# Start-up of the grouped convolution: conv-weight loads, tap selection and the first sample group's phase split rearranged across SP, ScalarE, VectorE and TensorE

A Trainium2 kernel in raw Bass, reviewed for correctness before it was run.

## The reference

~~~python
import numpy as np
import jax
import jax.numpy as jnp
def _softmax(x, axis=-1):
    return jax.nn.softmax(x, axis=axis)
def _gelu(x):
    return jax.nn.gelu(x, approximate=True)
def _silu(x):
    return jax.nn.silu(x)
def _sigmoid(x):
    return jax.nn.sigmoid(x)
def _layernorm(x, axis=-1, eps=1e-05):
    m = jnp.mean(x, axis=axis, keepdims=True)
    v = jnp.var(x, axis=axis, keepdims=True)
    return (x - m) / jnp.sqrt(v + eps)
def _scatter_add(tgt, idx, src, axis=0):
    return tgt.at[idx].add(src)
def _segment_sum(src, seg, n):
    return jax.ops.segment_sum(src, seg, n)
kernel_name = 'mk_adaln_ffn_d2_seqx_r8_b57a33'
def setup_inputs(seed: int=0):
    np.random.seed(seed)
    _w = jnp.asarray
    def _rec_inputs():
        import jax
        import jax.numpy as jnp
        _rk = jax.random.key(seed)
        x = -0.000125 + 0.9999 * jax.random.normal(jax.random.fold_in(_rk, 1), (128, 32, 512), jnp.float32)
        _lenS = 32 - jax.random.randint(jax.random.fold_in(_rk, 7), (128,), 0, max(1, 32 // 4) + 1, jnp.int32)
        _lenS2 = 32 - jax.random.randint(jax.random.fold_in(_rk, 8), (128,), 0, max(1, 32 // 4) + 1, jnp.int32)
        cond_128 = 0.0061147 + 1.02565 * jax.random.normal(jax.random.fold_in(_rk, 11), (128, 128), jnp.float32)
        fside_S_0 = -0.022604 + 0.987366 * jax.random.normal(jax.random.fold_in(_rk, 12), (32,), jnp.float32)
        return (x, cond_128, fside_S_0)
    x, cond_128, fside_S_0 = _rec_inputs()
    def _L0_cond_setup():
        import jax, jax.numpy as jnp
        import numpy as np
        from jax import lax
        N, C_IN, L = (32, 32, 512)
        C_OUT, K, GROUPS = (32, 9, 4)
        C_DIM, PAD, STRIDE = (128, 4, 1)
        key = jax.random.key(seed)
        k1, k2, k3, k4, k5 = jax.random.split(key, 5)
        x = jax.random.normal(k1, (N, C_IN, L), dtype=jnp.float32)
        c = jax.random.normal(k2, (N, C_DIM), dtype=jnp.float32)
        weight = jax.random.normal(k3, (C_OUT, C_IN // GROUPS, K), dtype=jnp.float32)
        c_weight = jax.random.normal(k4, (C_OUT, C_DIM), dtype=jnp.float32)
        bias = jax.random.normal(k5, (C_OUT,), dtype=jnp.float32)
        return {'x': x, 'c': c, 'weight': weight, 'c_weight': c_weight, 'bias': bias}
    _L0_cond_all = _L0_cond_setup()
    _L0_cond_in = {k: v for k, v in _L0_cond_all.items() if k in ('weight', 'c_weight')}
    del _L0_cond_all
    def _L0_ffn_setup():
        import jax, jax.numpy as jnp
        import numpy as np
        TOP_K = 2
        key = jax.random.key(seed)
        k0, k1, k2 = jax.random.split(key, 3)
        B, S, D, H, E = (4, 256, 512, 512, 8)
        sc = 1.0 / np.sqrt(D).astype(np.float32)
        x = jax.random.normal(k0, (B, S, D), dtype=jnp.float32)
        W_gate = jax.random.normal(k1, (D, E), dtype=jnp.float32) * sc
        b_gate = jnp.zeros((E,), dtype=jnp.float32)
        W_e = jax.random.normal(k2, (E, D, H), dtype=jnp.float32) * sc
        b_e = jnp.zeros((E, H), dtype=jnp.float32)
        return {'x': x, 'W_gate': W_gate, 'b_gate': b_gate, 'W_e': W_e, 'b_e': b_e}
    _L0_ffn_all = _L0_ffn_setup()
    _L0_ffn_in = {k: v for k, v in _L0_ffn_all.items() if k in ('W_gate', 'b_gate', 'W_e', 'b_e')}
    del _L0_ffn_all
    def _L1_cond_setup():
        import jax, jax.numpy as jnp
        import numpy as np
        K = 8
        T = 1.0
        D_EMBD = 128
        IN_C = 32
        OUT_C = 32
        BS = 32
        H = 512
        HID = 128
        key = jax.random.key(seed)
        ks = jax.random.split(key, 10)
        s = lambda fan_in: 1.0 / np.sqrt(fan_in)
        return {'x': jax.random.normal(ks[0], (BS, IN_C, H), dtype=jnp.float32), 'embedding': jax.random.normal(ks[1], (BS, D_EMBD), dtype=jnp.float32), 'W0': jax.random.normal(ks[2], (D_EMBD, HID), dtype=jnp.float32) * s(D_EMBD), 'b0': jnp.zeros((HID,), dtype=jnp.float32), 'W1': jax.random.normal(ks[3], (HID, HID), dtype=jnp.float32) * s(HID), 'b1': jnp.zeros((HID,), dtype=jnp.float32), 'W2': jax.random.normal(ks[4], (HID, K), dtype=jnp.float32) * s(HID), 'b2': jnp.zeros((K,), dtype=jnp.float32), 'weight': jax.random.normal(ks[5], (K, OUT_C, IN_C, 1), dtype=jnp.float32) * s(IN_C), 'bias_k': jax.random.normal(ks[6], (K, OUT_C), dtype=jnp.float32) * 0.1}
    _L1_cond_all = _L1_cond_setup()
    _L1_cond_in = {k: v for k, v in _L1_cond_all.items() if k in ('W0', 'b0', 'W1', 'b1', 'W2', 'b2', 'weight', 'bias_k')}
    del _L1_cond_all
    def _L1_ffn_setup():
        import jax, jax.numpy as jnp
        import numpy as np
        B, S, IN, OUT = (4, 256, 512, 512)
        PACK = 8
        def _dequant(qweight, scales, zeros):
            qw = jax.lax.bitcast_convert_type(qweight, jnp.uint32)
            shifts = jnp.arange(PACK, dtype=jnp.uint32) * jnp.uint32(4)
            nib = qw[:, None, :] >> shifts[None, :, None] & jnp.uint32(15)
            q = nib.reshape(-1, qw.shape[1]).astype(jnp.float32)
            return scales[:, 0][None, :] * q - zeros[:, 0][None, :]
        key = jax.random.key(seed)
        k1, k2, k3, k4, k5 = jax.random.split(key, 5)
        x = jax.random.normal(k1, (B, S, IN), dtype=jnp.float32)
        qweight = jax.random.randint(k2, (IN // PACK, OUT), 0, 2147483647, dtype=jnp.int32)
        scales = jax.random.uniform(k3, (OUT, 1), dtype=jnp.float32, minval=0.005, maxval=0.02)
        zeros = jax.random.uniform(k4, (OUT, 1), dtype=jnp.float32, minval=0.0, maxval=0.15)
        bias = jax.random.normal(k5, (OUT,), dtype=jnp.float32) * 0.02
        return {'x': x, 'qweight': qweight, 'scales': scales, 'zeros': zeros, 'bias': bias}
    _L1_ffn_all = _L1_ffn_setup()
    _L1_ffn_in = {k: v for k, v in _L1_ffn_all.items() if k in ('qweight', 'scales', 'zeros', 'bias')}
    del _L1_ffn_all
    return {'x': x, 'cond_128': cond_128, 'fside_S_0': fside_S_0, 'L0_cond_weight': _L0_cond_in['weight'], 'L0_cond_c_weight': _L0_cond_in['c_weight'], 'L0_ffn_W_gate': _L0_ffn_in['W_gate'], 'L0_ffn_b_gate': _L0_ffn_in['b_gate'], 'L0_ffn_W_e': _L0_ffn_in['W_e'], 'L0_ffn_b_e': _L0_ffn_in['b_e'], 'L1_cond_W0': _L1_cond_in['W0'], 'L1_cond_b0': _L1_cond_in['b0'], 'L1_cond_W1': _L1_cond_in['W1'], 'L1_cond_b1': _L1_cond_in['b1'], 'L1_cond_W2': _L1_cond_in['W2'], 'L1_cond_b2': _L1_cond_in['b2'], 'L1_cond_weight': _L1_cond_in['weight'], 'L1_cond_bias_k': _L1_cond_in['bias_k'], 'L1_ffn_qweight': _L1_ffn_in['qweight'], 'L1_ffn_scales': _L1_ffn_in['scales'], 'L1_ffn_zeros': _L1_ffn_in['zeros'], 'L1_ffn_bias': _L1_ffn_in['bias']}
def reference(x, cond_128, fside_S_0, L0_cond_weight, L0_cond_c_weight, L0_ffn_W_gate, L0_ffn_b_gate, L0_ffn_W_e, L0_ffn_b_e, L1_cond_W0, L1_cond_b0, L1_cond_W1, L1_cond_b1, L1_cond_W2, L1_cond_b2, L1_cond_weight, L1_cond_bias_k, L1_ffn_qweight, L1_ffn_scales, L1_ffn_zeros, L1_ffn_bias):
    import jax
    import jax.numpy as jnp
    def _L0_cond_ref(x, c, weight, c_weight, bias):
        import jax, jax.numpy as jnp
        import numpy as np
        from jax import lax
        N, C_IN, L = (32, 32, 512)
        C_OUT, K, GROUPS = (32, 9, 4)
        C_DIM, PAD, STRIDE = (128, 4, 1)
        out = lax.conv_general_dilated(x, weight, window_strides=(STRIDE,), padding=[(PAD, PAD)], dimension_numbers=('NCH', 'OIH', 'NCH'), feature_group_count=GROUPS)
        ctx = jnp.einsum('nd,od->no', c, c_weight)
        out = out + ctx[:, :, None] + bias[None, :, None]
        return out
    def _L0_ffn_ref(x, W_gate, b_gate, W_e, b_e):
        import jax, jax.numpy as jnp
        import numpy as np
        TOP_K = 2
        logits = x @ W_gate + b_gate
        _, top_idx = jax.lax.top_k(logits, TOP_K)
        y_all = jax.nn.relu(jnp.einsum('bsd,edh->bseh', x, W_e) + b_e)
        y = jnp.take_along_axis(y_all, top_idx[..., None], axis=2)
        return y.mean(axis=2)
    def _L1_cond_ref(x, embedding, W0, b0, W1, b1, W2, b2, weight, bias_k):
        import jax, jax.numpy as jnp
        import numpy as np
        K = 8
        T = 1.0
        D_EMBD = 128
        IN_C = 32
        OUT_C = 32
        BS = 32
        H = 512
        HID = 128
        h = jax.nn.gelu(embedding @ W0 + b0, approximate=False)
        h = jax.nn.gelu(h @ W1 + b1, approximate=False)
        att = jax.nn.softmax((h @ W2 + b2) / T, axis=-1)
        agg_w = jnp.einsum('bk,koi->boi', att, weight[..., 0])
        agg_b = att @ bias_k
        out = jnp.einsum('boi,bih->boh', agg_w, x) + agg_b[:, :, None]
        return out
    def _L1_ffn_ref(x, qweight, scales, zeros, bias):
        import jax, jax.numpy as jnp
        import numpy as np
        B, S, IN, OUT = (4, 256, 512, 512)
        PACK = 8
        def _dequant(qweight, scales, zeros):
            qw = jax.lax.bitcast_convert_type(qweight, jnp.uint32)
            shifts = jnp.arange(PACK, dtype=jnp.uint32) * jnp.uint32(4)
            nib = qw[:, None, :] >> shifts[None, :, None] & jnp.uint32(15)
            q = nib.reshape(-1, qw.shape[1]).astype(jnp.float32)
            return scales[:, 0][None, :] * q - zeros[:, 0][None, :]
        W = _dequant(qweight, scales, zeros)
        out = jnp.einsum('bsi,io->bso', x, W) + bias
        return out
    x = x + _L0_ffn_ref(_L0_cond_ref(x, cond_128, L0_cond_weight, L0_cond_c_weight, fside_S_0), L0_ffn_W_gate, L0_ffn_b_gate, L0_ffn_W_e, L0_ffn_b_e)
    x = x + _L1_ffn_ref(_L1_cond_ref(x, cond_128, L1_cond_W0, L1_cond_b0, L1_cond_W1, L1_cond_b1, L1_cond_W2, L1_cond_b2, L1_cond_weight, L1_cond_bias_k), L1_ffn_qweight, L1_ffn_scales, L1_ffn_zeros, L1_ffn_bias)
    return x
_drawn_inputs = setup_inputs
def setup_inputs(seed=0):
    import zlib
    import numpy as np
    out = dict(_drawn_inputs(seed))
    spreads = {'L0_ffn_b_gate': (0.0, 2.0),
     'L0_ffn_b_e': (0.0, 2.0),
     'L1_cond_b0': (0.0, 0.1),
     'L1_cond_b1': (0.0, 0.1),
     'L1_cond_b2': (0.0, 0.1)}
    factors = {'L1_cond_bias_k': 2.823, 'L1_ffn_bias': 64.0}
    for name, (base, spread) in spreads.items():
        noise = np.random.default_rng([zlib.crc32(name.encode()), seed]).standard_normal(out[name].shape)
        drawn = base * np.exp(spread * noise) if base else spread * noise
        out[name] = jnp.asarray(drawn.astype(out[name].dtype))
    for name, factor in factors.items():
        out[name] = (out[name] * factor).astype(out[name].dtype)
    return out
~~~

## The kernel before

This version passed the check below.

Parts that the change does not touch are left out, as marked.

~~~python
from contextlib import ExitStack
import numpy as np
import concourse.bass as bass
from concourse import mybir
F32 = mybir.dt.float32
BF16 = mybir.dt.bfloat16
F32R = mybir.dt.float32r
I32 = mybir.dt.int32
U32 = mybir.dt.uint32
ALU = mybir.AluOpType
ACT = mybir.ActivationFunctionType
AX = mybir.AxisListType
P = 128
N, C, L = 128, 32, 512
SUB = P // C
NG = N // SUB
TAPS, PAD, CG = 9, 4, 8
PH = L // P
B = 32
MH = P // B
SHIFTS = 3
KW = TAPS + 2 * (PH - 1)
E = 8
REGION = P + N * C
NT = (2 * N * C - E) // P + E
SURE = 2 * N * C // P
U = 4
XR = 4
FR = 8
DEPTH = 3
DR = 8
LK = L + 2
NO_PAIR = 1 << 20
EARLY = 8
AHEAD = 4
PRIMED = 4
BLOCKS = N * C // P
PARTS = 4
RS = B + 2
RK = 2 * B + 6
def live(i, n):
    return not isinstance(i, int) or 0 <= i < n
def wait(eng, sem, value):
    if not isinstance(value, int) or value > 0:
        eng.wait_ge(sem, value)
def stepped(eng, step, first, lo, hi, last):
    assert (hi - lo) % U == 0 and lo % U == 0
    for i in range(first, lo):
# ... lines 49 to 53 left out
    for i in range(hi, last):
        step(i, i % U)
def unrolled(step, first, last):
    for i in range(first, last):
        step(i, i % U)
def ring_count(i, j, ring):
    return (i - j % ring) * (16 // ring) + 16
def build_program(nc, x, cond, fside, conv_w, ctx_w, w_gate, b_gate, w_e, b_e,
                  w0, b0, w1, b1, w2, b2, mix_w, mix_b, qweight, scales, zeros, bias, out):
    ctx = ExitStack()
    with ctx:
        def sb(name, shape, dt=F32):
            return ctx.enter_context(nc.sbuf_tensor(name, shape, dt))
        def sem(name):
            return ctx.enter_context(nc.semaphore(name))
        def dram(name, shape):
            return nc.dram_tensor(name, shape, F32, kind="Internal").ap()
# ... lines 71 to 202 left out
        bank = [ctx.enter_context(nc.psum_tensor(f"bank{i}", [P, 512], F32)) for i in range(4)]
        ps_both = ctx.enter_context(nc.psum_tensor("bank45", [P, 2, 512], F32))
        bank += [ps_both[:, 0, :], ps_both[:, 1, :]]
        bank += [ctx.enter_context(nc.psum_tensor(f"bank{i}", [P, 512], F32)) for i in (6, 7)]
# ... lines 207 to 219 left out
        wfull_zero = sem("wfull_zero")
        convw_in = sem("convw_in")
        cond_in = sem("cond_in")
        fs_in = sem("fs_in")
        gate_in = sem("gate_in")
        gate_ident = sem("gate_ident")
        partial_ready = sem("partial_ready")
        bg_in = sem("bg_in")
        mlp_in = sem("mlp_in")
        q_in = sem("q_in")
        be_in = sem("be_in")
        we_in = sem("we_in")
        x_in = [sem(f"x_in{i}") for i in range(XR)]
        dve_taps = sem("dve_taps")
        act_taps = sem("act_taps")
        wT_done = sem("wT_done")
        wconv_ready = sem("wconv_ready")
# ... lines 237 to 242 left out
        deq = sem("deq")
        act_split = sem("act_split")
        dve_split = sem("dve_split")
        conv_done = sem("conv_done")
        hT_ready = sem("hT_ready")
# ... lines 248 to 280 left out
        first_in = [sem(f"first_in{i}") for i in range(PRIMED)]
        x3_in = [sem(f"x3_in{i}") for i in range(XR)]
        ya_ready = sem("ya_ready")
        y_ready = sem("y_ready")
        mixed_done = sem("mixed_done")
        terms_done = sem("terms_done")
        high_ready = sem("high_ready")
        thigh_ready = sem("thigh_ready")
        low_ready = sem("low_ready")
        tlow_ready = sem("tlow_ready")
        lin_done = sem("lin_done")
        biased_done = sem("biased_done")
        colsum_done = sem("colsum_done")
        scaled_ready = sem("scaled_ready")
        out_ready = sem("out_ready")
        out_out = [sem(f"out_out{i}") for i in range(2)]
        N_CONSTS = 18
        WARM_START = 8
        N_RANK = 10
        N_NIBBLES = N_RANK + 3 + 2 + 4 * 2
        N_DEQ = N_NIBBLES + 3 + 3 + 3
        zeros_t = orow_list[:, 0, :]
        lo1, hi1 = U, NG // 2
        mlp_first = NG - 10
        snap = hi1
        counted = snap - 1
        N_EARLY = 19
        lo2, hi2 = 2 * U, NT // U * U - 2 * U
        block = ctx.enter_context(nc.Block())
        def filled_by(g):
            return EARLY + E * (g + 2)
        def y_of(g):
            return htok[:, g, :] if g < PRIMED else y_t[:, g % FR, :]
        def pick_taps(copy, phases_of, taps_ready):
            for t in range(SHIFTS):
                for p in phases_of:
                    k0 = PH * t - p + PH - 1
                    ins = copy(wsel[:, t * PH + p, :, :], wfull[:, :, k0:k0 + PH].rearrange("o i q -> o q i"))
                ins.then_inc(taps_ready, 1)
        def list_of(a, ja):
            return first_list[a] if isinstance(a, int) and a < len(first_list) else xt[:, ja, :]
        def split_phase(copy, q, jq, jb, samples=slice(0, SUB)):
            return copy(phases[q * C:(q + 1) * C, jb, samples, 1:P + 1],
                        x_quad[jq].rearrange("c s (l q) -> c q s l", q=PH)[:, q, samples, :])
        for_dve, for_act = slice(0, SUB // 2), slice(SUB // 2, SUB)
        @block.sync
        def _(sp):
            sp.dma_start(x_quad[0], x_sub[0]).then_inc(x_in[0], 16)
            sp.wait_ge(wfull_zero, 1)
            for s in range(2):
                rows = slice(s * CG, (s + 1) * CG)
                sp.dma_start(wfull[rows, rows, PH - 1:PH - 1 + TAPS], conv_w[rows]).then_inc(convw_in, 16)
            sp.dma_start(cond_sb[:, :], cond).then_inc(cond_in, 16)
            sp.dma_start(cw_sb[:, :], ctx_w).then_inc(cond_in, 16)
            for g in range(1, XR):
                sp.dma_start(x_quad[g], x_sub[g]).then_inc(x_in[g], 16)
            for s in range(SUB):
                sp.dma_start(fs_col[s * C:(s + 1) * C, :], fside.rearrange("(c a) -> c a", a=1)).then_inc(fs_in, 16)
            def load_we(e):
                return sp.dma_start(we[:, bass.ds(e, 1), :, :].rearrange("m a p n -> m (a p n)"),
                                    w_e[bass.ds(e, 1)].rearrange("a (m p) n -> m (a p n)", p=PH)).then_inc(we_in, 16)
            def zero_head(e):
                return sp.dma_start(lists_d[bass.ds(e * REGION, P), :], zeros_t).then_inc(head_out, 16)
            sp.wait_ge(consts, N_CONSTS)
            load_we(0)
            zero_head(0)
            with sp.Fori(0, NG // XR - 1) as k:
                for j in range(XR):
                    sp.wait_ge(act_split, k * XR + j + 1)
                    sp.wait_ge(dve_split, k * XR + j + 1)
                    sp.dma_start(x_quad[j], x_sub[bass.ds(k * XR + XR + j, 1)].rearrange("a c s l -> c (a s) l")).then_inc(x_in[j], 16)
                load_we(k + 1)
                zero_head(k + 1)
            sp.wait_ge(early, N_EARLY)
            for j, s in enumerate(scattered):
                sp.wait_ge(s, 32 * len(range(j, counted, U)))
            row_reg = sp.alloc_register("row_reg")
            def list_step(s, j):
                a = s + U
                if live(a, NT):
                    ja = j
                    if isinstance(a, int) and a == EARLY:
                        sp.wait_ge(head_out, 16 * E)
                        for i, scat in enumerate(scattered):
                            sp.wait_ge(scat, 32 * len(range(i, NG, U)))
                        sp.wait_ge(tab_ready, 2)
                    if isinstance(a, int) and a < EARLY:
                        sp.reg_load(row_reg, tab_early[0:1, 0, a:a + 1])
                    else:
                        sp.reg_load(row_reg, tab[0:1, bass.ds(a - EARLY, 1)])
                    row = sp.snap(row_reg, min_val=0, max_val=E * REGION - P)
                    if isinstance(a, int) and a == XR:
                        sp.wait_ge(act_split, NG)
                        sp.wait_ge(dve_split, NG)
                    if not isinstance(a, int) or a >= XR:
                        wait(sp, lT_ready, a - XR + 1)
                        wait(sp, pair_ready, a - XR + 1)
                    for mh in range(MH):
                        sp.dma_start(list_of(a, ja)[mh * B:(mh + 1) * B, :].rearrange("r (h n) -> r h n", h=MH),
# ... lines 380 to 382 left out
            for s in range(-U, 20):
                list_step(s, s % U)
                if s >= 16:
                    g = s - 16
                    sp.dma_start(htok[:, g, :], x_g[g]).then_inc(x3_in[g % XR], 16)
            stepped(sp, list_step, 20, 20, hi2 - U, NT - U)
            def load_x(a):
                sp.dma_start(xt[:, a % XR, :], x_g[a]).then_inc(x3_in[a % XR], 16)
            def load_pairs(a):
                sp.dma_start(found[:, a % FR, :, :], pairs_g[a]).then_inc(pairs_in[a % FR], 16)
            sp.wait_ge(exp_done, NT)
            for g in range(PRIMED, PRIMED + DEPTH):
                for i, done in enumerate(result_out):
                    sp.wait_ge(done, 16 * len(range(i, min(filled_by(g), NT), U)))
                load_pairs(g)
                sp.wait_ge(lT_ready, len(range(NT)) - (NT - 1 - g) % XR)
                load_x(g)
            def row_step(g, j):
# ... lines 401 to 403 left out
                if a < NG:
                    wait(sp, ya_ready, a - XR + 1)
                    load_x(a)
                    wait(sp, y_ready, a - FR + 1)
# ... lines 408 to 412 left out
        def _(pool):
# ... lines 414 to 447 left out
            for dst, src in ((w0_sb[:, :], w0), (w1_sb[:, :], w1), (w2_sb[:, :], w2),
                             (b0_sb[:, :], b0.rearrange("(n a) -> n a", a=1)),
                             (b1_sb[:, :], b1.rearrange("(n a) -> n a", a=1)),
                             (b2_bc[:, :], b2.rearrange("(a e) -> a e", a=1).to_broadcast((P, E))),
                             (mixw_sb, mix_w.rearrange("k o i a -> k (o i a)")),
                             (mixb_w[:, :], mix_b)):
# ... lines 454 to 464 left out
            for s in range(NT):
                if s < PARTS:
                    pool.memset(token_rows[:, s * N * C // PARTS:(s + 1) * N * C // PARTS].bitcast(F32), 1.0).then_inc(mixb_one, 1)
                elif s < 2 * PARTS:
                    groups = slice((s - PARTS) * NG // PARTS, (s - PARTS + 1) * NG // PARTS)
                    pool.memset(mix_bd[:, groups, :], 0.0).then_inc(mixbd_zero, 1)
                pool.wait_ge(result_ready, s + 1)
                pool.wait_ge(pair_ready, s + 1)
                if s == EARLY:
                    for i, done in enumerate(result_out):
                        pool.wait_ge(done, 16 * len(range(i, EARLY, U)))
                pool.sem_inc(scatter2_go, 1)
                pool.indirect_dma_start(pairs_d, bass.IndirectOffsetOnAxis(ap=pair_i[:, s % DR:s % DR + 1], axis=0),
                                        ring_b[:, s % U, :], None, bounds_check=2 * N * C - 1,
                                        oob_is_err=False).then_inc(result_out[s % U], 16)
                for g in range(PRIMED):
                    if s == filled_by(g) + 2:
                        pool.wait_ge(deq, N_DEQ)
                        for i, done in enumerate(result_out):
                            pool.wait_ge(done, 16 * len(range(i, filled_by(g), U)))
                        wait(pool, y_ready, g - 1)
                        pool.dma_start(pairs_first[:, g % 2, :, :], pairs_g[g]).then_inc(first_in[g], 16)
            for a in range(PRIMED, NG):
                pool.wait_ge(x3_in[a % XR], ring_count(a, a % U, XR))
                pool.wait_ge(pairs_in[a % FR], (a - PRIMED) // FR * 16 + 16)
                pool.wait_ge(y_ready, a)
                wait(pool, out_ready, a - FR + 1)
                pool.tensor_tensor(y_of(a), xt[:, a % XR, :], found[:, a % FR, 0, :], ALU.add).then_inc(ya_ready, 1)
        @block.scalar
        def _(act):
            act.wait_ge(wfull_zero, 1)
            for s in range(2, C // CG):
                rows = slice(s * CG, (s + 1) * CG)
                act.dma_start(wfull[rows, rows, PH - 1:PH - 1 + TAPS], conv_w[rows]).then_inc(convw_in, 16)
            act.dma_start(bg_bc[:, :], b_gate.rearrange("(a e) -> a e", a=1).to_broadcast((P, E))).then_inc(bg_in, 16)
            act.wait_ge(ident_ready, 2)
            act.copy(g0[:, 0:1], ident[:, 0:1])
            act.wait_ge(convw_in, 16 * (C // CG))
            pick_taps(act.copy, range(PH // 2, PH), act_taps)
            def step1(g, j):
                if live(g, NG):
                    wait(act, conv_done, g + 1)
                    wait(act, tok_done, g - 1)
                    act.copy(hT[:, j % 2, :].rearrange("m (p s o) -> m s p o", p=PH, s=SUB),
                             ps_conv[j % 2][:, :].rearrange("m (s p o) -> m s p o", s=SUB, p=PH)).then_inc(hT_ready, 1)
                a = g + 2
                if live(a, NG):
                    ja = (j + 2) % U
                    wait(act, x_in[ja], ring_count(a, ja, XR))
                    wait(act, conv_done, a - 1)
                    split_phase(act.copy, 3, ja, j % 2)
                b = g - 2
                if live(b, NG):
                    jb = (j - 2) % U
                    wait(act, expert_ready, b + 1)
                    act.copy(token_list[:, jb, L:LK],
                             expert_of[:, bass.ds(b, 1), 0:2].rearrange("p a k -> p (a k)")).then_inc(key_ready, 1)
                a = g - 1
                if live(a, NG):
                    ja = (j - 1) % U
                    wait(act, partial_ready, a + 1)
                    wait(act, scattered[ja], (a - ja) * (32 // U))
                    if isinstance(g, int) and a == 0:
                        act.wait_ge(ctx_ready, SUB)
                    act.activation(htok[:, ja, :].rearrange("t (h p l) -> t p h l", h=MH, p=PH),
                                   gate_out[:, :, E:E + P].rearrange("t p (h l) -> t p h l", h=MH),
                                   ACT.Identity, bias=ctx_col[:, bass.ds(a, 1)]).then_inc(tok_ready, 1)
                a = g + 2
                if live(a, NG):
                    split_phase(act.copy, 2, (j + 2) % U, j % 2, for_act).then_inc(act_split, 1)
                if isinstance(g, int) and 0 <= g < 4:
                    e = slice(2 * g, 2 * g + 2)
                    act.dma_start(be_bc[:, e, :].rearrange("p e n -> p (e n)"),
                                  b_e[e].rearrange("(a e) n -> a (e n)", a=1).to_broadcast((P, 2 * L))).then_inc(be_in, 16)
                if isinstance(g, int) and g >= mlp_first:
                    if g == mlp_first:
                        act.wait_ge(mlp_in, 16 * 8)
                        act.wait_ge(mlp_mm, 1)
                        act.activation(g0[:, :], ps_misc[:, 0:N], ACT.Gelu, bias=b0_sb[:, 0:1]).then_inc(mlp_ev, 1)
                    if g == mlp_first + 1:
                        act.wait_ge(mlp_mm, 2)
                        act.activation(g1[:, :], ps_misc[:, 0:N], ACT.Gelu, bias=b1_sb[:, 0:1]).then_inc(mlp_ev, 1)
                    if g == mlp_first + 3:
                        act.wait_ge(mlp_ev, 5)
                        act.activation(att_x[:, :], att[:, :], ACT.Exp, accum_out=att_s[:, 0:1]).then_inc(mlp_ev, 1)
            act.wait_ge(pads_ready, 2)
            stepped(act, step1, -2, lo1, hi1, NG + 2)
            act.wait_ge(mlp_mm, 7)
            def step2(s, j):
                a = s
                if live(a, NT):
                    wait(act, sum_ready, a + 1)
                    wait(act, result_out[j], (a - j) * (16 // U))
                    act.activation(ring_b[:, j, :], ring_a[:, j % 2, :], ACT.Relu, scale=0.5).then_inc(result_ready, 1)
            def store_mix():
                act.wait_ge(mlp_ev, 11)
# ... lines 561 to 564 left out
            def load_mix_bias():
                act.wait_ge(mix_out, 48)
                act.wait_ge(mixb_one, PARTS)
                for half in range(2):
                    pair = 2 * B + 2 * half
                    act.dma_start(token_rows[pair:pair + 2, :].bitcast(F32),
                                  mixb_d[half:half + 1].rearrange("a n c -> a (n c)").to_broadcast((2, N * C))).then_inc(mix_in, 16)
            def load_mix(s):
                act.wait_ge(mixbd_zero, PARTS)
                rows = slice(s * C, (s + 1) * C)
                act.dma_start(mix_bd[rows, :, rows],
                              mix_d.rearrange("(g s) i o -> s i g o", s=SUB)[s]).then_inc(mix_in, 16)
            for s in range(lo2):
                step2(s, s % U)
                act.dma_start(words[s:P:8, :, :], qweight.rearrange("(q w) n -> w q n", q=PH)).then_inc(q_in, 16)
                if s == 1:
                    act.dma_start(scale_bc[:, :], scales.rearrange("n a -> a n").to_broadcast((P, L))).then_inc(q_in, 16)
                if s == 3:
                    act.dma_start(zero_bc[:, :], zeros.rearrange("n a -> a n").to_broadcast((P, L))).then_inc(q_in, 16)
                if s == 5:
                    act.dma_start(bias_bc[:, :], bias.rearrange("(a n) -> a n", a=1).to_broadcast((P, L))).then_inc(q_in, 16)
                if s == 6:
                    store_mix()
# ... lines 588 to 593 left out
            def high_sums(g):
                wait(act, terms_done, g + 1)
                act.copy(token_rows[0:RS, g * P:(g + 1) * P], ps_terms[g % 2][0:RS, 0:P]).then_inc(thigh_ready, 1)
            def high_part(a):
                wait(act, mixed_done, a + 1)
                wait(act, lin_done, a - 1)
                act.copy(high[:, a % 2, :], ps_mix[a % 2][:, :]).then_inc(high_ready, 1)
            stepped(act, step2, 28, 28, hi2, hi2)
            for s in range(hi2, NT):
                if s == NT - 3:
                    high_sums(1)
                if s == NT - 1:
                    high_part(2)
                step2(s, s % U)
                if s == 60:
                    high_part(0)
                if s == 63:
                    high_sums(0)
                    high_part(1)
            for a in range(2, NG, 2):
                if a > 2:
                    high_part(a)
                high_part(a + 1)
                high_sums(a)
                high_sums(a + 1)
        @block.vector
        def _(dve):
            def split_x(a, ja):
                wait(dve, x_in[ja], ring_count(a, ja, XR))
                wait(dve, conv_done, a - 1)
                split_phase(dve.tensor_copy, 0, ja, ja % 2)
                split_phase(dve.tensor_copy, 1, ja, ja % 2)
            def split_third(ja):
                split_phase(dve.tensor_copy, 2, ja, ja % 2, for_dve).then_inc(dve_split, 1)
            dve.memset(wfull[:, :, :], 0.0).then_inc(wfull_zero, 1)
            dve.wait_ge(convw_in, 16 * (C // CG))
            pick_taps(dve.tensor_copy, range(PH // 2), dve_taps)
            split_x(0, 0)
            for t in range(SHIFTS):
                dve.wait_ge(wT_done, t + 1)
                dve.tensor_copy(wconv[:, t, :, :].rearrange("k p o -> k (p o)"), ps_w[t][:, 0:P]).then_inc(wconv_ready, 1)
            split_third(0)
            dve.wait_ge(condT_done, 2)
            dve.tensor_copy(condT[:, :], ps_misc[:, 0:N]).then_inc(condT_ready, 1)
            dve.tensor_copy(cwT[:, :, :], ps_misc[:, N:N + C].rearrange("k (a c) -> k a c", a=1).to_broadcast((P, SUB, C))).then_inc(condT_ready, 1)
            deqs = [0]
            def deq_step(ins):
                deqs[0] += 1
                ins.then_inc(deq, 1)
                dve.wait_ge(deq, deqs[0])
            def odd_even():
                deq_step(dve.tensor_scalar(odd_i[:, :], lane_i[:, :], 1, None, ALU.bitwise_and))
                deq_step(dve.tensor_copy(odd[:, :], odd_i[:, :]))
                deq_step(dve.tensor_scalar(even[:, :], odd[:, :], -1.0, 1.0, ALU.mult, ALU.add))
            def nibble_shifts():
                dve.wait_ge(q_in, 16 * (8 + 3))
                deq_step(dve.tensor_scalar(nib_shift[:, :], lane_i[:, :], 7, None, ALU.bitwise_and))
                deq_step(dve.tensor_scalar(nib_shift[:, :], nib_shift[:, :], 2, None, ALU.logical_shift_left))
            def nibbles(first):
                nibble = orow[:, 1, :].bitcast(I32)
                for q in (first, first + 1):
                    deq_step(dve.tensor_scalar(nibble, words[:, q, :], nib_shift[:, 0:1], 15, ALU.logical_shift_right, ALU.bitwise_and))
                    deq_step(dve.tensor_copy(wq[:, q, :], nibble))
            def rank_masks():
                deq_step(dve.tensor_scalar(ones_r[:, :], zero_row[:, :], 1.0, None, ALU.add))
                deq_step(dve.tensor_scalar(cls_i[:, :], lane_i[:, :], 1, None, ALU.logical_shift_right))
                deq_step(dve.tensor_copy(cls_p[:, :], cls_i[:, :]))
                deq_step(dve.tensor_scalar(term[:, 3:4], cls_p[:, :], 0.0, -1.0, ALU.is_equal, ALU.mult))
                deq_step(dve.tensor_scalar(term[:, 0:1], cls_p[:, :], float(B // 2), -1.0, ALU.is_equal, ALU.mult))
# ... lines 663 to 679 left out
            def rank_split():
                deq_step(dve.tensor_tensor(full_low, full, full_high, ALU.subtract))
                deq_step(dve.tensor_scalar(full, full_high, even[0:RK, 0:1], None, ALU.mult))
                deq_step(dve.scalar_tensor_tensor(terms_w[:, :], full_low, odd[0:RK, 0:1], full, ALU.mult, ALU.add))
            split_x(1, 1)
            split_third(1)
            dve.wait_ge(consts, N_CONSTS)
            def context_columns():
                dve.wait_ge(ctx_mm, 1)
                dve.wait_ge(fs_in, 16 * SUB)
                for s in range(SUB):
                    rows = slice(s * C, (s + 1) * C)
                    dve.tensor_scalar(ctx_col[rows, :], ps_misc[rows, 0:N].rearrange("p (g s) -> p s g", s=SUB)[:, s, :],
                                      fs_col[rows, 0:1], None, ALU.add).then_inc(ctx_ready, 1)
                dve.wait_ge(gate_sum, 1)
                dve.wait_ge(ctx_ready, SUB)
                dve.tensor_tensor(gate_bias[:, :, :], ctx_col[:, :].rearrange("p (g a) -> p g a", a=1).to_broadcast((P, NG, E)),
                                  bank[0][:, 0:E].rearrange("p (a e) -> p a e", a=1).to_broadcast((P, NG, E)), ALU.mult).then_inc(gbias_ready, 1)
                dve.wait_ge(gbias_ready, 1)
                dve.wait_ge(bg_in, 16)
                dve.tensor_tensor(gate_bias[:, :, :], gate_bias[:, :, :],
                                  bg_bc[:, :].rearrange("p (a e) -> p a e", a=1).to_broadcast((P, NG, E)), ALU.add).then_inc(gbias_ready, 1)
            def mix_softmax(step):
                if step == 3:
# ... lines 704 to 717 left out
            def step1(g, j):
                a, b = g - 1, g - 2
                ja, jb = (j - 1) % U, (j - 2) % U
                if isinstance(g, int) and g >= mlp_first:
                    mix_softmax(g - mlp_first)
                if live(g, NG):
                    wait(dve, conv_done, g + 1)
                if live(g + 2, NG):
                    split_x(g + 2, (j + 2) % U)
                if isinstance(g, int) and g == 0:
                    context_columns()
                if live(a, NG):
                    wait(dve, tok_done, a + 1)
                    dve.tensor_reduce(partial[:, :], gate_out[:, :, 0:E].rearrange("t p e -> t e p"), AX.X, ALU.add).then_inc(partial_ready, 1)
                if live(b, NG):
                    wait(dve, rank_done, b + 1)
                    dve.tensor_tensor(picked[:, :, :], masks[:, :, :],
                                      ps_rank[:, 0:E].rearrange("p (a e) -> p a e", a=1).to_broadcast((P, 2, E)), ALU.mult).then_inc(picked_ready, 1)
                if isinstance(g, int) and b == counted - 1:
                    early_op(dve.tensor_scalar(tint[:, :], ps_rank[:, E:2 * E], 0.0, None, ALU.add))
                if live(a, NG):
                    wait(dve, partial_ready, a + 1)
                    if isinstance(g, int) and a == 0:
                        dve.wait_ge(gbias_ready, 2)
                    dve.tensor_tensor(logit[:, :], partial[:, :], gate_bias[:, bass.ds(a, 1), :].rearrange("p a e -> p (a e)"), ALU.add).then_inc(logit_ready, 1)
                if live(b, NG):
                    wait(dve, picked_ready, b + 1)
                if live(a, NG):
# ... lines 746 to 755 left out
                if live(a, NG):
# ... lines 757 to 760 left out
                    dve.tensor_tensor(masks[:, :, :], iota_e[:, :].rearrange("p (a e) -> p a e", a=1).to_broadcast((P, 2, E)),
                                      expert_of[:, bass.ds(a, 1), 1:3].rearrange("p a k -> p k a").to_broadcast((P, 2, E)), ALU.is_equal).then_inc(masks_ready, 1)
                    wait(dve, masks_ready, a + 1)
                    wait(dve, rank_done, a - 3)
# ... lines 765 to 817 left out
            def transpose_list(a, ja):
                wait(dve, list_in[ja], (a - ja) * (80 // XR) + 80)
                wait(dve, exp_done, a - AHEAD + 1)
                dve.transpose(lT[:, ja, :].rearrange("m (p h r) -> m h p r", p=PH, h=MH),
# ... lines 822 to 906 left out
            def step2(s, j):
                if live(s + AHEAD - 2, NT):
                    transpose_list(s + AHEAD - 2, (j + AHEAD - 2) % U)
                if isinstance(s, int) and s in side_work:
                    side_work[s]()
                if live(s, NT):
                    add_bias(s, j)
            def scale_bank(c):
# ... lines 915 to 957 left out
            def first_y(g):
                def add_pairs():
                    dve.wait_ge(x3_in[g % XR], 16)
                    dve.wait_ge(first_in[g], 16)
                    dve.tensor_tensor(htok[:, g, :], htok[:, g, :], pairs_first[:, g % 2, 0, :], ALU.add).then_inc(ya_ready, 1)
                    dve.wait_ge(ya_ready, g + 1)
                    dve.scalar_tensor_tensor(htok[:, g, :], htok[:, g, :], 1.0, pairs_first[:, g % 2, 1, :], ALU.mult, ALU.add,
                                             accum_out=ysum[:, g:g + 1]).then_inc(y_ready, 1)
                return add_pairs
            def first_low():
                dve.wait_ge(mix_in, 16 * (2 + SUB))
                low_part(0)
            def second_low():
                low_sums(0)
                low_part(1)
            side_work = {6: split_mix_bias, 9: rank_masks, 10: odd_even, 11: nibble_shifts, 12: lambda: nibbles(0), 13: lambda: nibbles(2),
                         17: rank_sums, 18: rank_rows, 19: rank_split, 61: first_low, 64: second_low, NT - 1: seam}
            for g in range(PRIMED):
                side_work[filled_by(g) + 5] = first_y(g)
            unrolled(step2, 6, NT)
            assert deqs[0] == N_DEQ
            for a in range(2, NG, 2):
                pair_step(a)
            scale_bank(NG - 1)
            out_row(NG - 2)
            out_row(NG - 1)
        @block.tensor
        def _(pe):
            def warm_up(times):
                for _ in range(times):
                    pe.transpose(bank[0][:, 0:P], ident[:, :], ident[:, :])
            pe.wait_ge(ident_ready, 2)
            warm_up(3 * WARM_START)
            for t in range(SHIFTS):
                pe.wait_ge(dve_taps, t + 1)
                pe.wait_ge(act_taps, t + 1)
                for p in range(PH):
                    mm = pe.transpose(ps_w[t][:, p * C:(p + 1) * C],
                                      wsel[:, t * PH + p, :, :].rearrange("o q i -> o (q i)"), ident[0:C, 0:C])
                mm.then_inc(wT_done, 1)
            pe.wait_ge(cond_in, 32)
            pe.transpose(ps_misc[:, 0:N], cond_sb[:, :], ident[:, :]).then_inc(condT_done, 1)
            pe.transpose(ps_misc[:, N:N + C], cw_sb[:, :], ident[0:C, 0:C]).then_inc(condT_done, 1)
            def context_products():
                pe.wait_ge(condT_ready, 2)
                pe.matmul(ps_misc[:, 0:N], cwT[:, :, :].rearrange("k s c -> k (s c)"), condT[:, :], start=True, stop=True).then_inc(ctx_mm, 1)
                pe.wait_ge(gate_in, 16)
                pe.wait_ge(consts, N_CONSTS)
                for p in range(PH):
                    mm = pe.matmul(bank[0][:, 0:E], one_row[:, 0:1].to_broadcast((P, P)), wg[:, p, 0:E],
                                   start=(p == 0), stop=(p == PH - 1))
                mm.then_inc(gate_sum, 1)
            def mix_layers(step):
                if step == 0:
                    pe.wait_ge(mlp_in, 16 * 8)
                    pe.matmul(ps_misc[:, 0:N], w0_sb[:, :], condT[:, :], start=True, stop=True).then_inc(mlp_mm, 1)
                if step == 1:
                    pe.wait_ge(mlp_ev, 1)
                    pe.matmul(ps_misc[:, 0:N], w1_sb[:, :], g0[:, :], start=True, stop=True).then_inc(mlp_mm, 1)
                if step == 2:
# ... lines 1018 to 1028 left out
            def count_ranks(a, ja):
                wait(pe, chosen_ready, a + 1)
                wait(pe, picked_ready, a)
                if isinstance(a, int) and a == counted:
                    pe.wait_ge(early, 1)
                if isinstance(a, int) and a == 0:
                    pe.wait_ge(consts, N_CONSTS)
                    pe.matmul(ps_rank[:, 0:2 * E], one_row[0:1, 0:1].to_broadcast((1, P)), rank_init[:, :], start=True, stop=False, skip_group_check=True)
                else:
                    pe.matmul(ps_rank[:, 0:E], others[:, :], chosen[:, (ja - 1) % U, :], start=False, stop=False, skip_group_check=True)
                pe.matmul(ps_rank[:, 0:E], before[:, :], chosen[:, ja, :], start=False, stop=False, skip_group_check=True)
                pe.matmul(ps_rank[:, E:2 * E], ones[:, :], chosen[:, ja, :], start=False, stop=True, skip_group_check=True).then_inc(rank_done, 1)
            def gate_and_rows(a, ja):
                wait(pe, hT_ready, a + 1)
                wait(pe, partial_ready, a)
                wait(pe, tok_ready, a)
                if isinstance(a, int) and a == 0:
                    pe.wait_ge(gate_in, 16)
                    pe.wait_ge(gate_ident, PH)
# ... lines 1048 to 1051 left out
            def step1(g, j):
                if live(g, NG):
                    wait(pe, act_split, g + 1)
                    wait(pe, dve_split, g + 1)
                    wait(pe, hT_ready, g - 1)
                    if isinstance(g, int) and g == 0:
                        pe.wait_ge(wconv_ready, SHIFTS)
                    for s in range(SUB):
# ... lines 1060 to 1063 left out
                    mm.then_inc(conv_done, 1)
                if isinstance(g, int) and g == 0:
                    context_products()
                for_rank = (count_ranks, g - 2, (j - 2) % U)
                for_gate = (gate_and_rows, g - 1, (j - 1) % U)
                last = isinstance(g, int) and g == NG
                for part, a, ja in (for_gate, for_rank) if last else (for_rank, for_gate):
                    if live(a, NG):
                        part(a, ja)
                if isinstance(g, int) and g >= mlp_first:
                    mix_layers(g - mlp_first)
            stepped(pe, step1, 0, lo1, hi1, NG)
            def product(s, j):
                if isinstance(s, int) and s < EARLY:
                    expert = pe.value_load(tab_early[0:1, 1, s:s + 1], min_val=0, max_val=E - 1)
                else:
# ... lines 1080 to 1087 left out
            def step2(s, j):
                if isinstance(s, int) and s >= SURE:
                    in_use = pe.value_load(tab[2:3, s - EARLY:s - EARLY + 1], min_val=0, max_val=1)
                    with pe.If(in_use > 0):
# ... lines 1092 to 1094 left out
                else:
                    product(s, j)
                if isinstance(s, int) and s == 15:
                    pe.wait_ge(deq, N_NIBBLES)
                    for q in range(PH):
# ... lines 1100 to 1111 left out
            pe.transpose(ps_misc[0:3, 256:256 + P], tab_f[:, :], ident[:, :]).then_inc(tab_done, 1)
            pe.matmul(ps_misc[:, 256 + P:256 + 2 * P], tab_f[:, 1:2].to_broadcast((P, P)), ident[:, :], start=True, stop=True).then_inc(tab_done, 1)
            for s in range(5, EARLY):
                product(s, s % U)
# ... lines 1116 to 1175 left out
_INS = ['x', 'cond_128', 'fside_S_0', 'L0_cond_weight', 'L0_cond_c_weight', 'L0_ffn_W_gate', 'L0_ffn_b_gate',
# ... lines 1177 to 1179 left out
def kernel(**inputs):
# ... lines 1181 to 1184 left out
    for name in _INS:
        a = np.ascontiguousarray(inputs[name])
        arrays[f"in_{name}"] = a
        args.append(nc.dram_tensor(f"in_{name}", a.shape, mybir.dt.from_np(a.dtype), kind="ExternalInput").ap())
    result = nc.dram_tensor("out", (N, C, L), F32, kind="ExternalOutput").ap()
# ... lines 1190 to 1193 left out
~~~

## The change

The change shortens the time to the first convolution. The first group's samples are split into phases while the conv weights are still loading: ScalarE takes phase 3 and VectorE takes phases 0 to 2, both ahead of the tap selection. SP now issues three of the four weight blocks, brings the second sample group forward and leaves ScalarE one weight load, and the bias broadcast moves behind the taps. The tap copies are rebalanced seven to five, and the TensorE warm-up is cut from 24 transposes to 20 to fit the shorter wait.

~~~diff
--- before.py
+++ after.py
@@ -310,11 +310,13 @@
         def filled_by(g):
             return EARLY + E * (g + 2)
         def y_of(g):
             return htok[:, g, :] if g < PRIMED else y_t[:, g % FR, :]
+        taps_of_dve = [range(3), range(2), range(2)]
+        taps_of_act = [range(3, PH), range(2, PH), range(2, PH)]
         def pick_taps(copy, phases_of, taps_ready):
             for t in range(SHIFTS):
-                for p in phases_of:
+                for p in phases_of[t]:
                     k0 = PH * t - p + PH - 1
                     ins = copy(wsel[:, t * PH + p, :, :], wfull[:, :, k0:k0 + PH].rearrange("o i q -> o q i"))
                 ins.then_inc(taps_ready, 1)
         def list_of(a, ja):
@@ -326,14 +328,15 @@
         @block.sync
         def _(sp):
             sp.dma_start(x_quad[0], x_sub[0]).then_inc(x_in[0], 16)
             sp.wait_ge(wfull_zero, 1)
-            for s in range(2):
+            for s in range(3):
                 rows = slice(s * CG, (s + 1) * CG)
                 sp.dma_start(wfull[rows, rows, PH - 1:PH - 1 + TAPS], conv_w[rows]).then_inc(convw_in, 16)
+            sp.dma_start(x_quad[1], x_sub[1]).then_inc(x_in[1], 16)
             sp.dma_start(cond_sb[:, :], cond).then_inc(cond_in, 16)
             sp.dma_start(cw_sb[:, :], ctx_w).then_inc(cond_in, 16)
-            for g in range(1, XR):
+            for g in range(2, XR):
                 sp.dma_start(x_quad[g], x_sub[g]).then_inc(x_in[g], 16)
             for s in range(SUB):
                 sp.dma_start(fs_col[s * C:(s + 1) * C, :], fside.rearrange("(c a) -> c a", a=1)).then_inc(fs_in, 16)
             def load_we(e):
@@ -492,24 +495,26 @@
                 pool.tensor_tensor(y_of(a), xt[:, a % XR, :], found[:, a % FR, 0, :], ALU.add).then_inc(ya_ready, 1)
         @block.scalar
         def _(act):
             act.wait_ge(wfull_zero, 1)
-            for s in range(2, C // CG):
-                rows = slice(s * CG, (s + 1) * CG)
-                act.dma_start(wfull[rows, rows, PH - 1:PH - 1 + TAPS], conv_w[rows]).then_inc(convw_in, 16)
-            act.dma_start(bg_bc[:, :], b_gate.rearrange("(a e) -> a e", a=1).to_broadcast((P, E))).then_inc(bg_in, 16)
+            rows = slice(3 * CG, 4 * CG)
+            act.dma_start(wfull[rows, rows, PH - 1:PH - 1 + TAPS], conv_w[rows]).then_inc(convw_in, 16)
             act.wait_ge(ident_ready, 2)
             act.copy(g0[:, 0:1], ident[:, 0:1])
+            act.wait_ge(x_in[0], 16)
+            split_phase(act.copy, 3, 0, 0).then_inc(act_split, 1)
             act.wait_ge(convw_in, 16 * (C // CG))
-            pick_taps(act.copy, range(PH // 2, PH), act_taps)
+            pick_taps(act.copy, taps_of_act, act_taps)
+            act.dma_start(bg_bc[:, :], b_gate.rearrange("(a e) -> a e", a=1).to_broadcast((P, E))).then_inc(bg_in, 16)
             def step1(g, j):
                 if live(g, NG):
                     wait(act, conv_done, g + 1)
                     wait(act, tok_done, g - 1)
                     act.copy(hT[:, j % 2, :].rearrange("m (p s o) -> m s p o", p=PH, s=SUB),
                              ps_conv[j % 2][:, :].rearrange("m (s p o) -> m s p o", s=SUB, p=PH)).then_inc(hT_ready, 1)
                 a = g + 2
-                if live(a, NG):
+                first = isinstance(g, int) and a == 0
+                if live(a, NG) and not first:
                     ja = (j + 2) % U
                     wait(act, x_in[ja], ring_count(a, ja, XR))
                     wait(act, conv_done, a - 1)
                     split_phase(act.copy, 3, ja, j % 2)
@@ -529,9 +534,9 @@
                     act.activation(htok[:, ja, :].rearrange("t (h p l) -> t p h l", h=MH, p=PH),
                                    gate_out[:, :, E:E + P].rearrange("t p (h l) -> t p h l", h=MH),
                                    ACT.Identity, bias=ctx_col[:, bass.ds(a, 1)]).then_inc(tok_ready, 1)
                 a = g + 2
-                if live(a, NG):
+                if live(a, NG) and not first:
                     split_phase(act.copy, 2, (j + 2) % U, j % 2, for_act).then_inc(act_split, 1)
                 if isinstance(g, int) and 0 <= g < 4:
                     e = slice(2 * g, 2 * g + 2)
                     act.dma_start(be_bc[:, e, :].rearrange("p e n -> p (e n)"),
@@ -625,15 +630,15 @@
                 split_phase(dve.tensor_copy, 1, ja, ja % 2)
             def split_third(ja):
                 split_phase(dve.tensor_copy, 2, ja, ja % 2, for_dve).then_inc(dve_split, 1)
             dve.memset(wfull[:, :, :], 0.0).then_inc(wfull_zero, 1)
+            split_x(0, 0)
+            split_phase(dve.tensor_copy, 2, 0, 0).then_inc(dve_split, 1)
             dve.wait_ge(convw_in, 16 * (C // CG))
-            pick_taps(dve.tensor_copy, range(PH // 2), dve_taps)
-            split_x(0, 0)
+            pick_taps(dve.tensor_copy, taps_of_dve, dve_taps)
             for t in range(SHIFTS):
                 dve.wait_ge(wT_done, t + 1)
                 dve.tensor_copy(wconv[:, t, :, :].rearrange("k p o -> k (p o)"), ps_w[t][:, 0:P]).then_inc(wconv_ready, 1)
-            split_third(0)
             dve.wait_ge(condT_done, 2)
             dve.tensor_copy(condT[:, :], ps_misc[:, 0:N]).then_inc(condT_ready, 1)
             dve.tensor_copy(cwT[:, :, :], ps_misc[:, N:N + C].rearrange("k (a c) -> k a c", a=1).to_broadcast((P, SUB, C))).then_inc(condT_ready, 1)
             deqs = [0]
@@ -986,9 +991,9 @@
             def warm_up(times):
                 for _ in range(times):
                     pe.transpose(bank[0][:, 0:P], ident[:, :], ident[:, :])
             pe.wait_ge(ident_ready, 2)
-            warm_up(3 * WARM_START)
+            warm_up(5 * WARM_START // 2)
             for t in range(SHIFTS):
                 pe.wait_ge(dve_taps, t + 1)
                 pe.wait_ge(act_taps, t + 1)
                 for p in range(PH):
~~~

## The check

The check is the build for the chip, then a run in the instruction-level simulator with its race detector on. The run must end, and the outputs must be finite and agree with the reference within bounds. The ways it can end:

A. it passes
B. a data race: two accesses to the same memory (SBUF, PSUM or DRAM) that nothing orders, a PSUM bank conflict among them
C. a semaphore race: a wait that different increments can meet, or an increment or clear that is not ordered with a wait and can change what the wait sees
D. deadlock or hang: instructions wait on each other for ever, whether the build finds the cycle, the simulator stops, or the run times out
E. NaN or inf turns up in an output or on the way
F. wrong values: finite, but they differ from the reference by more than the check allows
G. a read of memory that was never written or still holds another tile's data, or an access out of bounds
H. the build refuses the kernel: no space, an operand or instruction that the hardware rules do not allow, or a check of the builder such as low-precision accumulation
I. the chip stops the program with an error

## The review, before the run

**Pads of `phases` (least trusted).** The splits write only columns `1:P + 1`. The three-shift convolution also needs columns 0 and P+1 of each sample, so something else must zero them.

The start of the ScalarE and VectorE blocks is shown and contains no such write. The writer is almost certainly in the unseen GpSimd prologue and signals `pads_ready`.

The only visible wait on that semaphore is `act.wait_ge(pads_ready, 2)`, just before `stepped(act, step1, -2, ...)`. ScalarE reads no pad. VectorE already wrote the interior of `phases` without this wait in the passing version, so the pad writes do not overlap the interior. The wait therefore appears to exist to order the pads before TensorE: pads, `pads_ready`, ScalarE, `act_split`, TensorE.

Before the change, the first `act_split` increment came from `step1(-2)`, after that wait. Now `split_phase(act.copy, 3, 0, 0).then_inc(act_split, 1)` sits above it.

At g = 0 TensorE waits for `act_split` ≥ 1, `dve_split` ≥ 1 and `wconv_ready` ≥ 3; the `hT_ready` value is -1, so that wait is dropped. Its earlier waits are `ident_ready`, `dve_taps`, `act_taps` and `cond_in`.
- VectorE's part rests on `x_in[0]`, `convw_in` and `wT_done`.
- ScalarE's taps come before the pads wait.
- `consts` is waited for only after this convolution.

None of these carries `pads_ready`. The one remaining edge is `ident_ready`, which helps only if GpSimd writes the pads before the instruction that completes the identity. A separate `pads_ready` wait on ScalarE, which already waits for `ident_ready`, suggests that they come later.

From g = 1 on, `act_split` ≥ 2 is raised inside `step1(-1)`, after the wait. Only the first convolution is exposed. GpSimd has probably finished by then in time, so the values would be right and the fault would be a missing order. The Trainium skill, "Trainium Architecture — The Big Picture", says that engines run as independent processors ordered only through semaphores.

**Split counts.** NG is 32. ScalarE raises `act_split` once in the prologue and 31 times in the loop, because `first` suppresses both phase 3 and half of phase 2 for group 0. `first` is true only for the Python integer g = -2. VectorE copies the whole of phase 2 for group 0, so all four phases are covered with no overlap, and `dve_split` keeps its total. Safe.

**`x_quad[0]` reuse.** SP reloads it after `act_split` ≥ 1 and `dve_split` ≥ 1. Each increment is on that engine's last read of the slot. Safe.

**`x_in`.** Each ring slot still gets one initial load: 0, then 1, then `range(2, XR)`. Both readers of slot 0 wait for 16. Safe.

**Conv weights.** Three SP loads and one ScalarE load cover four disjoint blocks and raise `convw_in` to 64, the value waited for. Both issuers wait for `wfull_zero`. Safe.

**Taps.** VectorE takes 3+2+2 and ScalarE 1+2+2, which makes twelve. `phases_of[t]` is never empty, so `ins` is always fresh. Each engine raises its count once per shift, and TensorE waits for both at t+1. Safe.

**PSUM.** The warm-up still writes only `bank[0]`. Reads of `ps_w` are covered by `wconv_ready` ≥ 3 before the convolution. Moving `dve_split` ahead of those copies loses nothing, since that wait is separate. Safe.

**Deadlock.** The early splits need `x_in[0]`, from SP's first instruction, which waits for nothing. `ident_ready` does not depend on ScalarE in visible code. No cycle found.

**`bg_bc`.** Its load is later, but VectorE still waits for `bg_in` 16 in `context_columns`. Safe.

**Numerics and layouts.** These are the same copies on the same dtypes; ScalarE's half of phase 2 of group 0 only changes engine.

Chances: A 33%, B 59%, C 1%, D 2%, E 1%, F 1%, G 2%, H 1%, I 0%.

Forecast: B.

## The result

The version failed with a data race.

~~~text
RaceCondition: Single-core race (core 0)
READ(phases) without proper synchronization with prior op WRITE(phases) which is Pool instruction #8, but this READ is only synchronized with Pool instructions through #7.
Prior Instruction I-1555 :  PL Memset wait:S[ident_ready]>=2 out=[dt.float32@phases_set:[[1040, 128], [130, 8]]] mode=Const constant=0  update:S[pads_ready]++1
Current Instruction I-6206 :  PE Matmult wait:S[wconv_ready]>=3 out=[dt.float32@bank2_set:[[512, 128], [1, 128]]] in=[dt.float32@wconv_set:[[384, 128], [1, 128]], dt.float32@phases_set:[[1040, 128], [1, 128]]] start_tensor_calc=True stop_tensor_calc=False tile_size=(128, 128) tile_position=(0, 0) 
~~~

## The repair

A later version passed the same check. Against the failing version:

~~~diff
--- before.py
+++ after.py
@@ -494,18 +494,19 @@
                 wait(pool, out_ready, a - FR + 1)
                 pool.tensor_tensor(y_of(a), xt[:, a % XR, :], found[:, a % FR, 0, :], ALU.add).then_inc(ya_ready, 1)
         @block.scalar
         def _(act):
             act.wait_ge(wfull_zero, 1)
             rows = slice(3 * CG, 4 * CG)
             act.dma_start(wfull[rows, rows, PH - 1:PH - 1 + TAPS], conv_w[rows]).then_inc(convw_in, 16)
             act.wait_ge(ident_ready, 2)
             act.copy(g0[:, 0:1], ident[:, 0:1])
+            act.wait_ge(pads_ready, 2)
             act.wait_ge(x_in[0], 16)
             split_phase(act.copy, 3, 0, 0).then_inc(act_split, 1)
             act.wait_ge(convw_in, 16 * (C // CG))
             pick_taps(act.copy, taps_of_act, act_taps)
             act.dma_start(bg_bc[:, :], b_gate.rearrange("(a e) -> a e", a=1).to_broadcast((P, E))).then_inc(bg_in, 16)
             def step1(g, j):
                 if live(g, NG):
                     wait(act, conv_done, g + 1)
                     wait(act, tok_done, g - 1)
@@ -546,19 +547,18 @@
                         act.wait_ge(mlp_in, 16 * 8)
                         act.wait_ge(mlp_mm, 1)
                         act.activation(g0[:, :], ps_misc[:, 0:N], ACT.Gelu, bias=b0_sb[:, 0:1]).then_inc(mlp_ev, 1)
                     if g == mlp_first + 1:
                         act.wait_ge(mlp_mm, 2)
                         act.activation(g1[:, :], ps_misc[:, 0:N], ACT.Gelu, bias=b1_sb[:, 0:1]).then_inc(mlp_ev, 1)
                     if g == mlp_first + 3:
                         act.wait_ge(mlp_ev, 5)
                         act.activation(att_x[:, :], att[:, :], ACT.Exp, accum_out=att_s[:, 0:1]).then_inc(mlp_ev, 1)
-            act.wait_ge(pads_ready, 2)
             stepped(act, step1, -2, lo1, hi1, NG + 2)
             act.wait_ge(mlp_mm, 7)
             def step2(s, j):
                 a = s
                 if live(a, NT):
                     wait(act, sum_ready, a + 1)
                     wait(act, result_out[j], (a - j) * (16 // U))
                     act.activation(ring_b[:, j, :], ring_a[:, j % 2, :], ACT.Relu, scale=0.5).then_inc(result_ready, 1)
             def store_mix():
~~~

## Which parts matter

Each of these was run through the same check:

- only the part of the repair at lines 503 to 503 (from `act.wait_ge(x_in[0], 16)`) of the failing version: passed the check
- only the part of the repair at lines 555 to 555 (from `act.wait_ge(pads_ready, 2)`) of the failing version: failed with a data race, as before

## Why

**The fault.** The line that causes it is in the new ScalarE prologue:

`split_phase(act.copy, 3, 0, 0).then_inc(act_split, 1)`

It raises `act_split` to 1 before ScalarE has executed `act.wait_ge(pads_ready, 2)`. That wait still stands further down, just before `stepped(act, step1, -2, lo1, hi1, NG + 2)`.

**Why the position matters.** The splits write only columns `1:P + 1` of each sample in `phases`. The message shows who writes one of the remaining columns: a GpSimd Memset of constant 0 with output `phases_set:[[1040, 128], [130, 8]]`. A row holds 1040 elements, which is 2 buffers × 4 samples × 130 columns. Eight elements at step 130 are therefore one column of every sample in both buffers. The instruction starts at `ident_ready`>=2 and raises `pads_ready`.

The reader is a TensorE Matmult that carries `wconv_ready`>=3 and has `start_tensor_calc=True`. That wait is written under `if isinstance(g, int) and g == 0:`, so this is the convolution of group 0. Its window is 128 adjacent columns of a 130-column sample. The start offset is not printed.

**The order before the change.** The first `act_split` increment came from `step1(-2)`, after the wait on `pads_ready`. TensorE's `wait(pe, act_split, g + 1)` at g = 0 therefore stood for the pads as well: Memset, `pads_ready`, ScalarE, `act_split`, Matmult.

**The order after it.** `act_split` reaches 1 from ScalarE code that has waited for `wfull_zero`, `ident_ready` and `x_in[0]` only. TensorE's other waits up to that point are `ident_ready`, `dve_taps`, `act_taps`, `cond_in`, `dve_split` and `wconv_ready`. VectorE's share of these rests on `x_in[0]`, `convw_in` and `wT_done`. ScalarE's taps also come before the pads wait.

None of these carries `pads_ready`. Waiting for `ident_ready` does not help, because the Memset itself begins after `ident_ready`>=2. This is what the tool means by Pool instruction #8 when the read is synchronised only through #7.

Group 1 is covered. It needs `act_split` ≥ 2, which `step1(-1)` raises after the old wait, and the Memset covers both buffers.

**The repair.** The added `act.wait_ge(pads_ready, 2)` before `act.wait_ge(x_in[0], 16)` puts the wait back ahead of the first `act_split` increment and restores the old chain. That line alone passed the check. It is a cure and not a way to quiet the checker, since the zeros are now complete before TensorE can be released into the first convolution.

Deleting the old wait before `stepped(...)` has nothing to do with the fault. That part alone failed with a data race as before. With the new wait in place, the old one is redundant.

**What the evidence does not settle.** The opening GpSimd lines are left out, so which pad column instruction #8 writes, and what Pool instruction #7 is, stay open. The message also does not say whether the Memset had already finished in simulated time, nor whether the outputs would have been right.

## On a chip

It could do harm: the Trainium skill, "Trainium Architecture — The Big Picture", says that engines run in parallel and are ordered only by semaphores, so the first convolution could read a pad column before its zeros land and give wrong values at the sequence edges of group 0's convolution output. TensorE's warm-up, tap transposes and waits come first, so GpSimd may usually finish in time. The code shows the missing order, but no chip run is shown.

## The review in hindsight

The forecast was right, and for the reported reason. Two steps decided it. The first was asking what the one visible `pads_ready` wait was for, given that ScalarE reads no pad. The second was listing every wait TensorE passes before group 0's convolution and finding that "None of these carries `pads_ready`".

The review had to infer that GpSimd writes the pads, and that it does so after the identity is complete. The tool message confirmed both for the Memset it names.

The remark that GpSimd "has probably finished by then in time, so the values would be right" is shown by no run. The finding of a missing order did not rest on it. No real flaw.

## What to carry to other kernels

When a semaphore increment is moved earlier on its engine, list the waits it has jumped over. Each may have been passing on an order that a third engine relied on, even where the moved instruction does not need it. Here `act_split` said "phase split done" and, through an earlier `pads_ready` wait, also "pads zeroed". Then check the first trip on its own, because later increments may still come after the old wait and hide the gap.
